# A change to a kernel

A Trainium2 kernel in raw Bass. Each change is traced through the code before it is run; then its result is given, and at the end why.

## The inputs

From the reference program:

~~~python
kernel_name = 'mk_prb_d2_jaxref_r8_1b3f9f'
~~~

The reference program's inputs, by name, type and shape:

~~~text
L0_attn_seq: float32 [4, 256, 256]
L0_attn_w_norm: float32 [256]
L0_attn_w_qkv: float32 [256, 6144]
L0_attn_w_out: float32 [2048, 256]
L0_attn_pm: float32 [2, 32, 16, 64]
L0_ffn_weight: float32 [256, 256]
L0_ffn_bias: float32 [256]
L0_ffn_ln_gamma: float32 [256]
L0_ffn_ln_beta: float32 [256]
L1_attn_w_qkv: float32 [2560, 256]
L1_attn_w_o: float32 [256, 2048]
L1_ffn_w_fc: float32 [1024, 256]
L1_ffn_w_proj: float32 [256, 1024]
~~~

## The kernel

This version passes the check below. Parts that the changes do not touch are left out, as marked.

~~~python
from contextlib import ExitStack
import numpy as np
import concourse.bass as bass
from concourse import mybir
F32 = mybir.dt.float32
F32R = mybir.dt.float32r
BF16 = mybir.dt.bfloat16
ALU = mybir.AluOpType
ACT = mybir.ActivationFunctionType
AX = mybir.AxisListType
P = 128
B, SEQ, DIM = 4, 256, 256
KC = DIM // P
H, DH = 32, 64
HKV = 4
# ... lines 16 to 25 left out
ITS = B * HKV
UNITS = 6
# ... lines 28 to 49 left out
def build(nc, seq, w_qkv0, w_out0, pm, w_ffn0, bias0, w_qkv1, w_o1, w_fc, w_proj, vec, const, out):
    with ExitStack() as ctx:
        def sb(name, shape, dt=F32):
            return ctx.enter_context(nc.sbuf_tensor(name, shape, dt))
        def sem(name):
            return ctx.enter_context(nc.semaphore(name))
        bank = [ctx.enter_context(nc.psum_tensor(f"bank{i}", [P, 512], F32)) for i in range(8)]
# ... lines 57 to 63 left out
        tok = sb("tok", [P, 5, 8])
        fstat = sb("fstat", [P, 8, 12])
        fmv = sb("fmv", [P, 8, 2])
        ffac = sb("ffac", [P, 8, 8])
# ... lines 68 to 70 left out
        wscale = sb("wscale", [P, 4])
# ... lines 72 to 79 left out
        def at(name, offset, shape, dt=F32):
            ends[0] = max(ends[0], offset + 4 * int(np.prod(shape[1:])))
            return nc.alloc_sbuf_tensor_at(name, shape, dt, offset=base + offset)
        K = 1024
        y0 = at("y0", 0, [P, B, 2, DIM])
        qkvT = [at(f"qkvT_{w}", 20 * K * i, [P, KC, QKV1], F32R) for i, w in enumerate(("hi", "lo"))]
        xT = [at(f"xT_{w}", 40 * K + 8 * K * i, [P, KC, B * SEQ], F32R) for i, w in enumerate(("hi", "lo"))]
        fcT = at("fcT", 56 * K, [P, KC, FF], F32R)
        projT = at("projT", 64 * K, [P, FF // P, DIM], F32R)
        woT = [at(f"woT_{w}", 72 * K + 16 * K * i, [P, HC, DIM], F32R) for i, w in enumerate(("hi", "lo"))]
        nat_qkv = at("nat_qkv", 20 * K, [P, KC, QKV1])
        nat_fc = at("nat_fc", 56 * K, [P, KC, FF])
        nat_proj = at("nat_proj", 64 * K, [P, FF // P, DIM])
        nat_o = at("nat_o", 88 * K, [P, HC, DIM])
        wq0T = at("wq0T", 104 * K, [P, HC, DIM])
        wout0 = at("wout0", 120 * K, [P, HC, DIM])
        y1 = at("y1", 104 * K, [P, B, 2, DIM])
        ffn_h = [at(f"ffn_h{t}", k * K, [P, FF]) for t, k in enumerate((112, 116, 128, 132, 104, 108, 112, 116))]
        oT = [at(f"oT_{w}", (148 + 4 * j) * K, [P, 4, SEQ], F32R) for j, w in enumerate(("hi", "lo"))]
        q_hi = [at(f"q_hi{i}", k * K, [P, HG // 2, SEQ], F32R) for i, k in enumerate((168, 104))]
        k_pad = [at(f"k_pad{i}", k * K, [P, HKV, 2, P], F32R) for i, k in enumerate((184, 108))]
        qT = [at(f"qT{i}", 120 * K + 8 * K * i, [P, HG, SEQ], F32R) for i in range(2)]
# ... lines 102 to 106 left out
        yT_full = at("yT_full", 156 * K, [P, B, 512])
        split_hi = at("split_hi", 156 * K, [P, 2, SEQ], F32R)
        split_lo = at("split_lo", 158 * K, [P, 2, 2, SEQ], F32R)
        rope_a = at("rope_a", 164 * K, [P, 2, SEQ])
        rope_b = at("rope_b", 166 * K, [P, 2, SEQ])
        kT = [at(f"kT{i}", k * K, [P, HKV, 2, SEQ], F32R) for i, k in enumerate((172, 140))]
# ... lines 113 to 116 left out
        small = at("small", 149 * K, [P, 4, 2 * H * B])
        m0 = at("m0", 153 * K, [2 * H + 1, DIM])
        gT = at("gT", 154 * K, [2 * H, DIM])
        g0 = at("g0", 155 * K, [P, KC, 2 * H])
        xrT = at("xrT", 172 * K, [P, KC, B * P])
        probT0 = at("probT0", 176 * K, [2 * H + 1, B * P])
        nat_ffn0 = at("nat_ffn0", 178 * K, [P, KC, DIM])
        ffn0T = at("ffn0T", 178 * K, [P, KC, DIM], F32R)
# ... lines 125 to 130 stand in the diff
        ld = {n: sem("ld_" + n) for n in ("x", "cst", "vec", "bias", "pm", "ffn0", "o", "fc", "proj", "rope")}
        ld_wq0 = [sem(f"ld_wq0_{i}") for i in range(WQ0_PIECES)]
        ld_wout = [sem(f"ld_wout_{i}") for i in range(WQ0_PIECES)]
# ... lines 134 to 139 stand in the diff
        y0_done, y1_done = sem("y0_done"), sem("y1_done")
# ... lines 141 to 148 stand in the diff
        s0_full, s0_out = sem("s0_full"), sem("s0_out")
        e_in, e_out, prob0, p0_T, p0_done = sem("e_in"), sem("e_out"), sem("prob0"), sem("p0_T"), sem("p0_done")
        o0_full, o0_added = sem("o0_full"), sem("o0_added")
        y1_T, y1_hi, y1_lo = sem("y1_T"), sem("y1_hi"), sem("y1_lo")
        f_fac, f_fc, f_gelu, f_norm, f_y, f_T, f_hi, f_lo, f_out, f_add = (
            sem("f_" + n) for n in ("fac", "fc", "gelu", "norm", "y", "T", "hi", "lo", "out", "add"))
        full = {6: sem("full6"), 7: sem("full7")}
        out_full, out_added = sem("out_full"), sem("out_added")
        v_zero, pad_zero = sem("v_zero"), sem("pad_zero")
        raw_done, rope_done, split_done = sem("raw_done"), sem("rope_done"), sem("split_done")
        turn_landed = [sem(f"turn_landed{i}") for i in range(2)]
        placed = [sem(f"placed{i}") for i in range(2)]
        s_full, s_max, s_exp, t_full, t_hi, t_lo, pv_done = (sem(n) for n in
                                                             ("s_full", "s_max", "s_exp", "t_full", "t_hi", "t_lo", "pv_done"))
        v_hi, v_done, rs_done, s_norm, o_hi, o_done = sem("v_hi"), sem("v_done"), sem("rs_done"), sem("s_norm"), sem("o_hi"), sem("o_done")
        stored = sem("stored")
        block = ctx.enter_context(nc.Block())
        BANK_O, BANK_OUT = 4, 5
        BANKS_S = (0, 1, 7)
        TILES = 8
        STEPS = TILES + 2
        def of_batch(it):
            return it // HKV, it % HKV
        def fills_at(it, u):
            b, g = of_batch(it)
            if u == 3 and it + 2 < ITS:
                return [("q", it + 2, 0)]
            if u == 0 and it + 1 < ITS:
                return [("q", it + 1, 1)]
            if u == 4 and g == 1 and b + 1 < B:
                return [("k", b + 1)]
            if u == 4 and g == 2 and b + 1 < B:
                return [("v", b + 1)]
            return []
        FILLS_IN = {0: [("k", 0)], 1: [("q", 0, 0)], 3: [("q", 0, 1)], 4: [("v", 0)], 6: [("q", 1, 0)]}
# ... lines 184 to 187 left out
        FILL = ([f for step in sorted(FILLS_IN) for f in FILLS_IN[step]]
# ... lines 189 to 192 left out
        BLOCKS = [f for f in FILL if f[0] in ("q", "k")]
# ... lines 194 to 204 left out
        def emptied(engine, f):
            if f[0] == "v":
                engine.wait_ge(v_done, f[1] + 1)
            else:
                engine.wait_ge(raw_done, BLOCK[f] + 1)
# ... lines 210 to 245 left out
        def _(sp):
            sp.dma_start(pmT[:, :, :, :], pm[:, 0:2, :, :]).then_inc(ld["pm"], 16)
            piece = HC // WQ0_PIECES
            sp.dma_start(x[:, :, :, :], seq.rearrange("b (p e) d -> p b e d", e=2)).then_inc(ld["x"], 16)
            for i in range(WQ0_PIECES):
                own = slice(piece * i, piece * i + piece)
                sp.dma_start(wq0T[:, own, :], w_qkv0[:, own, :]).then_inc(ld_wq0[i], 16)
                if i == 1:
                    sp.dma_start(cst[:, 0:C_QC], const[:, 0:C_QC]).then_inc(ld["cst"], 16)
            sp.dma_start(nat_ffn0[:, :, :], w_ffn0).then_inc(ld["ffn0"], 16)
            sp.dma_start(nat_fc[:, :, :], w_fc).then_inc(ld["fc"], 16)
            for i in range(WQ0_PIECES):
                own = slice(piece * i, piece * i + piece)
                sp.dma_start(wout0[:, own, :], w_out0[:, own, :]).then_inc(ld_wout[i], 16)
            sp.dma_start(nat_proj[:, :, :], w_proj).then_inc(ld["proj"], 16)
            for i, own in enumerate((slice(2048, QKV1), slice(0, 1024))):
                sp.dma_start(nat_qkv[:, :, own], w_qkv1[:, :, own]).then_inc(ld_qkv[i], 16)
            sp.dma_start(cst[:, C_QC:C_ALL], const[:, C_QC:C_ALL]).then_inc(ld["rope"], 16)
            sp.dma_start(nat_qkv[:, :, 1024:2048], w_qkv1[:, :, 1024:2048]).then_inc(ld_qkv[2], 16)
            sp.dma_start(nat_o[:, :, :], w_o1).then_inc(ld["o"], 16)
            rows = out.rearrange("b (p e) d -> p b e d", e=2)
            def turn_halves(n):
                sp.wait_ge(raw_done, n + 1)
                if n >= 2:
                    sp.wait_ge(rope_done, rotated(n - 2))
                for h in range(2):
                    sp.dma_start(turned[h:P:2, n % 2, :], raw[1 - h:P:2, n % 2, :]).then_inc(turn_landed[n % 2], 16)
            def place_heads(n):
                what, *which = BLOCKS[n]
                sp.wait_ge(split_done, n + 1)
                if what == "q":
                    it, half = which
                    if it == 1:
                        sp.wait_ge(f_T, 2 * 4)
                    if it >= 2:
                        sp.wait_ge(s_full, (it - 2) * UNITS + 3 * half + 3)
                else:
                    b = which[0]
                    if b >= 2:
                        sp.wait_ge(s_full, (b - 1) * HKV * UNITS)
                for w in range(2):
                    own = slice(DH * w, DH * w + DH)
                    low = split_lo[own, n % 2, :, :].bitcast(F32)
                    if what == "q":
                        high = q_hi[it % 2][own, 2 * half:2 * half + 2, :].bitcast(F32)
                    else:
                        high = split_hi[own, :, :].bitcast(F32)
                    for s, src in enumerate((high, low)):
                        if what == "q":
                            sp.dma_start(qT[it % 2][DH * s:DH * s + DH, 4 * half + w:4 * half + 4:2, :].bitcast(F32), src).then_inc(placed[n % 2], 16)
                        else:
                            for z in range(2):
                                sp.dma_start(kT[b % 2][DH * z:DH * z + DH, w:HKV:2, s, :].bitcast(F32), src).then_inc(placed[n % 2], 16)
                    if what == "k":
                        for z in range(2):
                            sp.dma_start(k_pad[b % 2][DH * z:DH * z + DH, w:HKV:2, z, :].bitcast(F32), low[:, :, 0:P]).then_inc(placed[n % 2], 16)
            turn_halves(0)
            for n in range(len(BLOCKS)):
                if n + 1 < len(BLOCKS):
                    turn_halves(n + 1)
                place_heads(n)
                if BLOCKS[n][0] == "q" and BLOCKS[n][2] == 1 and BLOCKS[n][1] in (7, 11, 15):
# ... lines 308 to 316 stand in the diff
            act.dma_start(m0[2 * H:2 * H + 1, :], bias0.rearrange("(a n) -> a n", a=1)).then_inc(ld["bias"], 16)
            act.wait_ge(blk_done, 1)
            nc.scalar.activation(table_use[:, 0:1], table_use[:, 1:2], ACT.Exp)
            def sign(n, w, out, done):
                act.wait_ge(tern_in, n + 1)
                nc.scalar.activation(out, w, ACT.Sign, bias=neg_magic[:, 0:1]).then_inc(done, 1)
            act.wait_ge(g_full, 1)
            nc.scalar.activation(gT[:, :], bank[6][0:2 * H, 0:DIM], ACT.Copy).then_inc(gT_done, 1)
            act.wait_ge(ld["vec"], 16)
            def turned_x(b):
                return bank[b][:, :].rearrange("p (k t) -> p k t", k=KC)
            def keys_x(b):
                act.wait_ge(yT_in, b + 1)
                for k in range(KC):
                    ins = nc.scalar.activation(xrT[:, k, P * b:P * b + P], turned_x(b)[:, k, P:2 * P], ACT.Identity,
                                               scale=vecs[:, 2, k:k + 1])
                ins.then_inc(xr_done, 1)
            def whole_x(b):
                for k in range(KC):
# ... lines 336 to 341 stand in the diff
            nc.scalar.activation(g0[:, :, :], bank[4][:, 0:P].rearrange("p (k n) -> p k n", k=KC), ACT.Copy).then_inc(g_done, 1)
            keys_x(2)
            keys_x(3)
# ... lines 345 to 354 stand in the diff
            act.wait_ge(m_full, 1)
            nc.scalar.activation(m0[0:2 * H, :], bank[7][0:2 * H, 0:DIM], ACT.Copy).then_inc(m_done, 1)
            def weight_hi(n):
                what, j = W_UNITS[n]
# ... lines 359 to 362 left out
                nat, hi, _ = unit_places(n)
                nc.scalar.activation(hi, nat, ACT.Copy).then_inc(w_hi, 1)
            def weights_hi(first, end):
                for n in range(first, end):
# ... lines 367 to 376 stand in the diff
                for k in range(KC):
                    ins = nc.scalar.activation(xT[0][:, k, SEQ * b:SEQ * b + SEQ].rearrange("p (t e) -> p t e", e=2),
                                               ps[:, k, :, :], ACT.Copy)
                ins.then_inc(y1_hi, 1)
            def empty(fills):
                for f in fills:
                    if f[0] != "v":
# ... lines 384 to 387 left out
                        nc.scalar.activation(raw[:, n % 2, :], ps[:, :], ACT.Copy).then_inc(raw_done, 1)
            def gelu(t):
                act.wait_ge(f_fc, t + 1)
                if t % 2 == 0:
                    act.wait_ge(f_fac, t // 2 + 1)
                for half in range(2):
                    ins = nc.scalar.activation(ffn_h[t][:, 512 * half:512 * half + 512],
                                               bank[2 * (t % 2) + half][:, :], ACT.Gelu, scale=ffac[:, t, 0:1])
                ins.then_inc(f_gelu, 1)
            def hidden_hi(t, half):
                if 0 <= t < TILES:
                    act.wait_ge(f_T, 2 * t + half + 1)
                    nc.scalar.activation(hT[t % 2][0][:, 4 * half:4 * half + 4, :],
                                         hidden_bank(half)[:, :].rearrange("p (k n) -> p k n", k=4),
                                         ACT.Copy).then_inc(f_hi, 1)
            def probs(n):
# ... lines 404 to 406 left out
                first = unit_columns(u).start
                for j in range(heads):
                    own = score_bank(n)[:, wide * j:wide * j + wide]
                    ins = nc.scalar.activation(own, own, ACT.Exp, bias=neg_max[it % 2][:, first + j:first + j + 1],
                                               accum_out=sums[it % 2][:, first + j:first + j + 1])
                ins.then_inc(s_exp, 1)
            def probs_T(n):
# ... lines 414 to 416 left out
                nc.scalar.activation(probT[0][:, n % 4, :], bank[2 + n % 2][:, :], ACT.Copy).then_inc(t_hi, 1)
            def heads_hi(it, i):
                act.wait_ge(pv_done, it * 4 + i + 1)
                nc.scalar.activation(group_place(it, i)[0], group_bank(), ACT.Copy).then_inc(o_hi, 1)
# ... lines 421 to 440 left out
            for step in range(STEPS):
# ... lines 442 to 454 left out
                if step == WCOL_STEP:
                    act.wait_ge(wcol_full, 1)
                    nc.scalar.activation(wcol[:, :], bank[6][:, 0:DIM], ACT.Copy).then_inc(wcol_done, 1)
                if step == WCOL_STEP - 2:
                    act.wait_ge(ld["cst"], 16)
                    act.wait_ge(lo0_done, B)
                    nc.scalar.activation(ones_r[:, :], cst[:, C_ONE:C_ONE + P], ACT.Copy).then_inc(ones_done, 1)
# ... lines 462 to 470 left out
        def _(pool):
# ... lines 472 to 476 left out
            for par in range(2):
                own = v[par][:, :].rearrange("p (n d) -> p n d", d=DH)[:, 0:33:2, :]
                pool.memset(own.bitcast(F32), 0.0).then_inc(v_zero, 1)
            pool.wait_ge(zeroed, 3)
            def pad(i):
                for z in range(2):
                    own = k_pad[i][DH * (1 - z):DH * (1 - z) + DH, :, z, :]
                    pool.memset(own.bitcast(F32), 0.0).then_inc(pad_zero, 1)
# ... lines 485 to 491 left out
            def own(ins, n):
                ins.then_inc(rope_done, 1)
                pool.wait_ge(rope_done, n)
            root(tok[:, 0:1, :], 1)
            root(tok[:, 4:5, :], 2)
# ... lines 497 to 500 left out
            def weights_lo(first, end):
                for n in range(first, end):
                    weight_lo(n)
            def batch_root(b):
                own = slice(2 * b, 2 * b + 2)
                root(tok[:, 0:2, own], b + 3)
                pool.wait_ge(root_out, b + 3)
                pool.tensor_tensor(tok[:, 3, own], tok[:, 3, own], tok[:, 0, own], ALU.mult).then_inc(nb_done, 1)
# ... lines 509 to 512 left out
            ins.then_inc(const_done, 1)
            for b in range(B):
                pool.wait_ge(x_hi, b + 1)
                at = slice(SEQ * b, SEQ * b + SEQ)
                pool.tensor_tensor(xT[1][:, :, at], yT_full[:, b, :].rearrange("p (k t) -> p k t", k=KC),
# ... lines 518 to 530 stand in the diff
            batch_root(3)
            normal1(3)
            made = [0]
            def own_done(ins):
                made[0] += 1
                own(ins, made[0])
            def rope_products(n):
                at = C_KC if BLOCKS[n][0] == "k" else C_QC
                cos, sin = (cst[:, a:a + SEQ].rearrange("p (j t) -> p j t", j=1).to_broadcast([P, 2, SEQ]) for a in (at, at + SEQ))
                whole, half = (t[:, n % 2, :].rearrange("p (j t) -> p j t", j=2) for t in (raw, turned))
# ... lines 541 to 543 left out
                pool.tensor_tensor(rope_a[:, :, :], whole, cos, ALU.mult)
                pool.wait_ge(turn_landed[n % 2], 32 * (n // 2 + 1))
                own_done(pool.tensor_tensor(rope_b[:, :, :], half, sin, ALU.mult))
            def rope_sums(n):
# ... lines 548 to 552 left out
                else:
                    _, it, part = BLOCKS[n]
                    hi = q_hi[it % 2][:, 2 * part:2 * part + 2, :]
                    if it >= 2:
                        pool.wait_ge(s_full, (it - 2) * UNITS + 3 + part)
# ... lines 558 to 563 stand in the diff
            tile_root(0)
            weights_lo(3, 4)
            tile_root(1)
            rope_products(0)
            tile_root(2)
# ... lines 569 to 582 left out
            pool.wait_ge(root_out, TILES + B + 2)
            pad(1)
            rope_products(3)
            rope_sums(3)
            weights_lo(8, 10)
            for n in range(4, len(BLOCKS)):
# ... lines 589 to 594 stand in the diff
            def link(ins):
                count[0] += 1
                ins.then_inc(s_dve, 1)
                dve.wait_ge(s_dve, count[0])
            def ask(dst, src, eps):
                dve.tensor_scalar(dst, src, eps, None, ALU.add).then_inc(root_in, 1)
            def layer_stats(tiles):
                for t in tiles:
                    ins = dve.bn_stats(stats[:, t, :], x[:, t // 2, t % 2, :])
                link(ins)
                for t in tiles:
                    ins = dve.bn_aggr(mv[:, t, :], stats[:, t, :])
                link(ins)
            r, c, ms, rc, f1 = (tok[:, i, :] for i in (0, 1, 2, 0, 4))
            mean, var = mv[:, :, 0], mv[:, :, 1]
# ... lines 610 to 616 left out
            for w, blk in enumerate((blk_k, blk_v)):
                own = blk[:, :].rearrange("p (c n) -> p c n", n=68)
                for s in range(2):
                    rows = slice(DH * s, DH * s + DH)
                    ins = dve.tensor_copy(own[rows, :, 2 * s:2 * s + 2], pmT[rows, :, w, :].rearrange("p j c -> p c j"))
# ... lines 622 to 624 left out
            dve.tensor_scalar(rc, var, 1.0 + EPS_LN, EPS_LN * EPS_LN, ALU.mult, ALU.add).then_inc(root_in, 1)
            link(dve.tensor_scalar(ms, var, EPS_LN, None, ALU.add))
            link(dve.reciprocal(ms, ms))
            link(dve.tensor_tensor(ms, ms, var, ALU.mult))
            link(dve.tensor_scalar(c, ms, EPS_LN, None, ALU.add))
            link(dve.reciprocal(c, c))
            link(dve.tensor_scalar(ms, ms, EPS_RMS, None, ALU.add))
            dve.tensor_tensor(f1, ms, c, ALU.mult).then_inc(root_in, 1)
            dve.wait_ge(root_out, 1)
            for t in range(8):
                ins = dve.tensor_scalar(y0[:, t // 2, t % 2, :], x[:, t // 2, t % 2, :], mean[:, t:t + 1], rc[:, t:t + 1],
                                        ALU.subtract, ALU.mult)
# ... lines 637 to 639 left out
            dve.tensor_reduce(wsum[:, 0:1], nat_ffn0[:, :, :], AX.XY, ALU.add, apply_absolute_value=True).then_inc(sum_in, 1)
            dve.wait_ge(ld["fc"], 16)
            dve.tensor_reduce(wsum[:, 1:2], nat_fc[:, :, :], AX.XY, ALU.add, apply_absolute_value=True).then_inc(sum_in, 1)
            def rounded(w, inverse):
                dve.tensor_scalar(w, w, inverse, MAGIC, ALU.mult, ALU.add).then_inc(tern_in, 1)
            dve.wait_ge(s0_full, 1)
            dve.wait_ge(root_out, 2)
            for b in range(B):
                at = slice(2 * H * b, 2 * H * b + 2 * H)
                ins = dve.tensor_scalar(small[:, 3, at], bank[6][:, at], f1[:, 2 * b + 1:2 * b + 2], DH ** -0.5, ALU.mult, ALU.mult)
            ins.then_inc(s0_out, 1)
            dve.wait_ge(s0_out, 1)
            pair = small[:, :, :].rearrange("p w (n j) -> p w n j", j=2)
            top = small[:, 2, 0:H * B]
            link(dve.tensor_tensor(top, pair[:, 3, :, 0], pair[:, 3, :, 1], ALU.max))
# ... lines 655 to 677 stand in the diff
                return dve.reciprocal(winv[:, n:n + 1], winv[:, n:n + 1])
            dve.wait_ge(sum_out, 2)
            link(weight_scale(1, bank[5][:, 1:2]))
            rounded(nat_fc[:, :, :], winv[:, 1:2])
            def add0(b):
                dve.wait_ge(o0_full, b + 1)
                dve.tensor_tensor(x[:, b, :, :], x[:, b, :, :], out0_bank(b)[:, :].rearrange("p (e n) -> p e n", e=2),
                                  ALU.add).then_inc(o0_added, 1)
            def stats1(b):
                dve.wait_ge(o0_added, b + 1)
                layer_stats((2 * b, 2 * b + 1))
# ... lines 689 to 703 stand in the diff
                for k in range(KC):
                    at = slice(SEQ * b, SEQ * b + SEQ)
                    ins = dve.tensor_tensor(xT[1][:, k, at].rearrange("p (t e) -> p t e", e=2), ps[:, k, :, :],
                                            xT[0][:, k, at].bitcast(F32).rearrange("p (t e) -> p t e", e=2), ALU.subtract)
                ins.then_inc(y1_lo, 1)
            add0(0)
# ... lines 710 to 718 stand in the diff
            dve.wait_ge(scaled, 1)
            def hidden_stats(t):
                dve.wait_ge(f_gelu, t + 1)
                dve.bn_stats(fstat[:, t, 0:6], ffn_h[t][:, 0:512])
                link(dve.bn_stats(fstat[:, t, 6:12], ffn_h[t][:, 512:1024]))
                link(dve.bn_aggr(fmv[:, t, :], fstat[:, t, :]))
# ... lines 725 to 731 stand in the diff
                dve.tensor_scalar(ffac[:, t, 4:5], ffac[:, t, 3:4], fmv[:, t, 0:1], -1.0, ALU.mult, ALU.mult).then_inc(f_norm, 1)
            def hidden_lo(t, half):
                dve.wait_ge(f_hi, 2 * t + half + 1)
                dve.tensor_tensor(hT[t % 2][1][:, 4 * half:4 * half + 4, :], hidden_bank(half)[:, :].rearrange("p (k n) -> p k n", k=4),
                                  hT[t % 2][0][:, 4 * half:4 * half + 4, :].bitcast(F32), ALU.subtract).then_inc(f_lo, 1)
            def ffn_add(t):
                dve.wait_ge(f_out, t + 1)
                part = x[:, t // 2, t % 2, :]
                dve.scalar_tensor_tensor(part, bank[5][:, 0:DIM], ffac[:, t, 3:4], part, ALU.mult, ALU.add).then_inc(f_add, 1)
            def values(b):
                if b < 2:
                    dve.wait_ge(v_zero, b + 1)
                val = filled_by(dve, ("v", b))[:, :].rearrange("p (c g d) -> p c g d", c=2, g=HKV)
# ... lines 745 to 758 left out
            def normalise(n):
                dve.wait_ge(s_exp, n + 1)
                _, heads, _, wide = unit_heads(n % UNITS)
                own = unit_columns(n % UNITS)
                par = n // UNITS % 2
                dve.reciprocal(rsum[par][:, own], sums[par][:, own]).then_inc(rs_done, 1)
                dve.wait_ge(rs_done, n + 1)
                share = rsum[par][:, own].rearrange("p (h k) -> p h k", k=1).to_broadcast([P, heads, wide])
# ... lines 767 to 769 left out
                dve.tensor_tensor(a, e, share, ALU.mult).then_inc(s_norm, 1)
            def probs_lo(n):
                dve.wait_ge(t_hi, n + 1)
                hi, lo = (w[:, n % 4, :] for w in probT)
                dve.tensor_tensor(lo, bank[2 + n % 2][:, :], hi.bitcast(F32), ALU.subtract).then_inc(t_lo, 1)
            def heads_lo(it, i):
                dve.wait_ge(o_hi, it * 4 + i + 1)
                hi, lo = group_place(it, i)
                dve.tensor_tensor(lo, group_bank(), hi.bitcast(F32), ALU.subtract).then_inc(o_done, 1)
            def add_out(b):
                dve.wait_ge(out_full, b + 1)
# ... lines 781 to 795 stand in the diff
                    maxima(n)
                if 1 <= n < N_UNITS + 1:
                    normalise(n - 1)
                if 2 <= n < N_UNITS + 2:
# ... lines 800 to 808 left out
            hidden_scale(1)
            for step in range(1, STEPS):
                t = step - 1
                if t < TILES:
# ... lines 813 to 816 left out
                if t < TILES:
# ... lines 818 to 821 left out
                if step in (1, 2):
                    hidden_scale(step + 1)
                empty(FILLS_IN.get(step, ()))
                for n in SLOTS_AT.get(step, ()):
# ... lines 826 to 832 stand in the diff
                for j, a in enumerate(blocks):
                    ins = pe.transpose(ps[:, P * j:P * j + P], a, ident)
                return ins
            ones = cst[:, C_ONE:C_ONE + P]
            def g_products(i):
                pe.wait_ge(ld_wq0[i], 16)
                for c in range(4 * i, 4 * i + 4):
                    ins = pe.matmul(bank[6][0:2 * H, 0:DIM], blk_k[:, 64 * c:64 * c + 64], wq0T[:, c, :], start=c == 0, stop=c == HC - 1)
                if i == WQ0_PIECES - 1:
                    ins.then_inc(g_full, 1)
            def m_products(i):
                pe.wait_ge(ld_wout[i], 16)
                for c in range(4 * i, 4 * i + 4):
                    ins = pe.matmul(bank[7][0:2 * H, 0:DIM], blk_v[:, 64 * c:64 * c + 64], wout0[:, c, :], start=c == 0, stop=c == HC - 1)
                if i == WQ0_PIECES - 1:
                    ins.then_inc(m_full, 1)
# ... lines 849 to 854 left out
            def keep_busy(b, count):
                for _ in range(count):
                    pe.matmul(bank[b][:, :], idle_in[:, 0:P], idle_in[:, :], start=True, stop=True)
# ... lines 858 to 862 left out
            for b in range(B):
# ... lines 864 to 866 left out
                transposes(bank[b], [y0[:, b, e, P * k:P * k + P] for k in range(KC) for e in range(2)]).then_inc(yT_in, 1)
                if b == 1:
                    pe.wait_ge(gT_done, 1)
                    for k in range(KC):
                        ins = pe.transpose(bank[4][:, 2 * H * k:2 * H * k + 2 * H], gT[:, P * k:P * k + P], cst[0:2 * H, C_ID:C_ID + 2 * H])
                    ins.then_inc(g_T, 1)
            m_products(0)
            pe.wait_ge(g_done, 1)
            for b in range(B):
                pe.wait_ge(xr_done, b + 1)
                for k in range(KC):
                    ins = pe.matmul(bank[6][:, 2 * H * b:2 * H * b + 2 * H], xrT[:, k, P * b:P * b + P], g0[:, k, :],
                                    start=k == 0, stop=k == KC - 1)
            ins.then_inc(s0_full, 1)
            sum_up(0, bank[5][:, 0:1])
            sum_up(1, bank[5][:, 1:2])
            m_products(1)
            m_products(2)
            def ffn_0(b):
                if b == 0:
                    pe.wait_ge(tern0, 1)
                    pe.wait_ge(full_done, B)
                if b == 2:
                    pe.wait_ge(tern_in, 2)
                pe.wait_ge(lo0_done, b + 1)
                for e in range(2):
                    for k in range(KC):
                        for s in range(2):
                            col = SEQ * b + P * e
                            pe.matmul(out0_bank(b)[:, DIM * e:DIM * e + DIM], xT[s][:, k, col:col + P], ffn0T[:, k, :],
                                      start=e == 0 and k == 0 and s == 0, stop=False, skip_group_check=True)
            def attention_0(b):
                for e in range(2):
                    p = probT0[:, P * b:P * b + P] if e else cst[0:2 * H + 1, C_EVEN:C_EVEN + P]
                    ins = pe.matmul(out0_bank(b)[:, DIM * e:DIM * e + DIM], p, m0[:, :], start=False, stop=e == 1,
                                    skip_group_check=True)
# ... lines 903 to 908 stand in the diff
                    pe.wait_ge(y1_lo, 2)
# ... lines 910 to 920 stand in the diff
            pe.wait_ge(ld["bias"], 16)
            attention_0(0)
            ffn_0(1)
            attention_0(1)
# ... lines 925 to 929 left out
            sum_up(2, bank[3][:, 0:1])
            def fc(t):
                if t >= 2:
                    pe.wait_ge(f_gelu, t - 1)
                elif t == 0:
# ... lines 935 to 939 left out
                col = SEQ * (t // 2) + t % 2
                for half in range(2):
                    n = 0
                    for k in range(KC):
                        for s in range(2):
                            ins = pe.matmul(bank[2 * (t % 2) + half][:, :], xT[s][:, k, col:col + 2 * P - 1:2],
                                            fcT[:, k, 512 * half:512 * half + 512], start=n == 0, stop=n == 3)
                            n += 1
                ins.then_inc(f_fc, 1)
            def hidden_T(t, half):
                pe.wait_ge(f_gelu, t + 1)
                if t:
                    pe.wait_ge(f_lo, 2 * t + half - 1)
                elif half:
                    pe.wait_ge(y1_lo, 1)
                transposes(hidden_bank(half), [ffn_h[t][:, P * k:P * k + P] for k in range(4 * half, 4 * half + 4)]).then_inc(f_T, 1)
            def proj(t):
                pe.wait_ge(f_lo, 2 * t + 2)
                if t >= 1:
                    pe.wait_ge(f_add, t)
# ... lines 960 to 969 left out
            def column_sums():
                emptied(pe, ("v", 0))
                pe.wait_ge(tern_proj, 2)
                pe.wait_ge(ones_done, 1)
                for c in range(FF // P):
                    ins = pe.matmul(bank[6][:, 0:DIM], ones_r[:, :], projT[:, c, :], start=c == 0, stop=c == FF // P - 1)
                ins.then_inc(wcol_full, 1)
# ... lines 977 to 983 left out
            def project_heads(f, b, cols):
                place = next_place(f)
                if f[1] < HKV:
                    pe.wait_ge(w_lo, W_AT["qkvT", cols // 256] + 1)
                if f == ("k", 0):
                    pe.wait_ge(o0_added, B)
                if f == ("q", 0, 1):
                    pe.wait_ge(y1_lo, B)
                if f == ("q", 1, 0):
                    pe.wait_ge(wcol_done, 1)
# ... lines 994 to 1001 left out
                ins.then_inc(full[place], 1)
            def project_values(f, b):
                place = next_place(f)
# ... lines 1005 to 1015 left out
                ins.then_inc(full[place], 1)
# ... lines 1017 to 1025 left out
            def scores(n):
# ... lines 1027 to 1034 left out
                elif n == 0:
                    pe.wait_ge(f_gelu, TILES - 1)
                elif n == 2:
                    pe.wait_ge(f_lo, 2 * TILES)
# ... lines 1039 to 1052 left out
            def prob_T(n):
# ... lines 1054 to 1056 left out
                elif n == 0:
                    pe.wait_ge(f_gelu, TILES)
                else:
                    pe.wait_ge(f_lo, 2 * TILES)
                transposes(bank[2 + n % 2], [prob[n % 3][:, P * j:P * j + P] for j in range(4)]).then_inc(t_full, 1)
            def heads_out(it, i):
# ... lines 1063 to 1067 left out
                if g == 0 and i == 0:
                    emptied(pe, ("v", b))
                chunks = len(GROUPS[i])
                m, last = 0, 2 * 3 * chunks - 1
                for odd in range(2):
                    for k in range(chunks):
                        for w, s in W:
                            z = 2 * ((2 * g + k) * 2 + w) + 1 - odd
                            if chunks == 1:
                                p = probT[s][:, units[0] % 4, :].rearrange("p (h q) -> p h q", q=P)[:, odd:4:2, :]
                            else:
                                at_unit = units[0] % 4
                                p = probT[s][:, at_unit:at_unit + 2, P * (2 * odd + k):P * (2 * odd + k) + P]
# ... lines 1081 to 1087 stand in the diff
                    if b == 0:
                        pe.wait_ge(f_add, TILES)
                    else:
# ... lines 1091 to 1104 stand in the diff
                if n < N_UNITS:
                    scores(n)
                if 2 <= n < N_UNITS + 2:
                    prob_T(n - 2)
                if group_at(n):
# ... lines 1110 to 1116 stand in the diff
                t = step - 1
                if 0 <= t < TILES:
                    hidden_T(t, 0)
                    hidden_T(t, 1)
                if step < TILES:
                    fc(step)
                if step < B - 1:
                    turn_tokens(step + 1)
                if t >= 1:
                    proj(t - 1)
                fill(FILLS_IN.get(step, ()))
                if step == WCOL_STEP:
                    column_sums()
                for n in SLOTS_AT.get(step, ()):
# ... lines 1131 to 1136 stand in the diff
_VECS = ["L0_ffn_ln_gamma", "L0_ffn_ln_beta", "L0_attn_w_norm"]
def laid_out(name, a):
    def by_rows(w):
        return w.reshape(-1, P, w.shape[-1]).transpose(1, 0, 2)
    if name == "L1_attn_w_qkv":
        turned = (H + HKV) * DH
# ... lines 1143 to 1152 left out
def kernel(**inputs):
# ... lines 1154 to 1161 left out
    arrays["vec_dram"] = np.ascontiguousarray(np.stack([np.asarray(inputs[n]).reshape(KC, P) for n in _VECS]).transpose(2, 0, 1))
    args.append(nc.dram_tensor("vec_dram", (P, len(_VECS), KC), F32, kind="ExternalInput").ap())
    arrays["const_dram"] = constants()
    args.append(nc.dram_tensor("const_dram", (P, C_ALL), F32, kind="ExternalInput").ap())
    args.append(nc.dram_tensor("out_0_dram", (B, SEQ, DIM), F32, kind="ExternalOutput").ap())
# ... lines 1167 to 1169 left out
~~~

## The check

Each version is built for the chip and then run in the instruction-level simulator with its race detector on. The run must end, and the outputs must be finite and agree with the reference within bounds. A version can fail by a data race, a semaphore race, a deadlock, NaN or inf, wrong values, a read of memory that it has not written, or a refusal by the build. The simulator fills memory that was never written with NaN and refuses most reads of bytes that still belong to an earlier tile.

## Change 1, to the kernel above

~~~diff
--- before.py
+++ after.py
@@ -125,6 +125,7 @@
         pmT = at("pmT", 184 * K, [P, 2, 2, HC])
         ones_r = at("ones_r", 162 * K, [P, P], F32R)
         wcol = at("wcol", 163 * K, [P, DIM])
+        mean_out = at("mean_out", 204 * K + 512, [P, DIM])
         idle_in = at("idle_in", 136 * K, [P, 512], BF16)
         abs_out = at("abs_out", 164 * K, [P, FF // P * DIM])
         assert base + ends[0] <= nc.sbuf_usable_end, (base, ends[0], nc.sbuf_usable_end)
@@ -134,6 +135,8 @@
         ld_qkv = [sem(f"ld_qkv_{i}") for i in range(3)]
         s_dve = sem("s_dve")
         yT_in, full_done, x_hi, xr_done = sem("yT_in"), sem("full_done"), sem("x_hi"), sem("xr_done")
+        y1_even = sem("y1_even")
+        out_part, last_added = sem("out_part"), sem("last_added")
         w_hi, w_lo = sem("w_hi"), sem("w_lo")
         root_in, root_out = sem("root_in"), sem("root_out")
         const_done = sem("const_done")
@@ -141,8 +144,8 @@
         sum_in, sum_out, proj_sum, scaled = sem("sum_in"), sem("sum_out"), sem("proj_sum"), sem("scaled")
         tern0, tern_fc, tern_proj = sem("tern0"), sem("tern_fc"), sem("tern_proj")
         lo0_done, idle_ready = sem("lo0_done"), sem("idle_ready")
-        tern_in, nb_done, ones_done, wcol_full, wcol_done, f_mean = (
-            sem(n) for n in ("tern_in", "nb_done", "ones_done", "wcol_full", "wcol_done", "f_mean"))
+        tern_in, nb_done, ones_done, wcol_full, wcol_done, f_share, f_mean = (
+            sem(n) for n in ("tern_in", "nb_done", "ones_done", "wcol_full", "wcol_done", "f_share", "f_mean"))
         zeroed, blk_zero, blk_done = sem("zeroed"), sem("blk_zero"), sem("blk_done")
         gT_done, g_T = sem("gT_done"), sem("g_T")
         g_full, g_done, m_full, m_done = sem("g_full"), sem("g_done"), sem("m_full"), sem("m_done")
@@ -308,9 +311,10 @@
                     b = BLOCKS[n][1] // HKV - 1
                     sp.wait_ge(out_added, b + 1)
                     sp.dma_start(rows[:, b, :, :], x[:, b, :, :]).then_inc(stored, 16)
-            sp.wait_ge(out_added, B)
-            sp.dma_start(rows[:, B - 1, :, :], x[:, B - 1, :, :]).then_inc(stored, 16)
-            sp.wait_ge(stored, 16 * B)
+            for e in range(2):
+                sp.wait_ge(last_added, e + 1)
+                sp.dma_start(rows[:, B - 1, e, :], x[:, B - 1, e, :]).then_inc(stored, 16)
+            sp.wait_ge(stored, 16 * (B + 1))
         @block.scalar
         def _(act):
             act.dma_start(vecs[:, :, :], vec).then_inc(ld["vec"], 16)
@@ -336,6 +340,10 @@
                     ins = nc.scalar.activation(yT_full[:, b, 256 * k:256 * k + 256], turned_x(b)[:, k, :], ACT.Identity,
                                                bias=vecs[:, 1, k:k + 1], scale=vecs[:, 0, k:k + 1])
                 ins.then_inc(full_done, 1)
+            def high_part(b):
+                act.wait_ge(full_done, b + 1)
+                nc.scalar.activation(xT[0][:, :, SEQ * b:SEQ * b + SEQ],
+                                     yT_full[:, b, :].rearrange("p (k t) -> p k t", k=KC), ACT.Copy).then_inc(x_hi, 1)
             keys_x(0)
             keys_x(1)
             act.wait_ge(g_T, 1)
@@ -345,10 +353,14 @@
             whole_x(0)
             whole_x(1)
             whole_x(2)
+            high_part(0)
+            high_part(1)
             act.wait_ge(e_in, 1)
             nc.scalar.activation(small[:, 1, :], small[:, 0, :], ACT.Exp).then_inc(e_out, 1)
             whole_x(3)
             sign(0, nat_ffn0[:, :, :], ffn0T[:, :, :], tern0)
+            high_part(2)
+            high_part(3)
             nc.scalar.activation(table_use[:, 0:1], table_use[:, 1:2], ACT.Gelu)
             act.wait_ge(p0_T, 1)
             nc.scalar.activation(probT0[0:2 * H, :], bank[4][0:2 * H, :], ACT.Copy).then_inc(p0_done, 1)
@@ -367,10 +379,9 @@
                     weight_hi(n)
             def normal1(b):
                 act.wait_ge(nb_done, b + 1)
-                for t in (2 * b, 2 * b + 1):
-                    ins = nc.scalar.activation(y1[:, b, t % 2, :], x[:, b, t % 2, :], ACT.Identity, bias=tok[:, 3, t:t + 1],
-                                               scale=tok[:, 0, t:t + 1])
-                ins.then_inc(y1_done, 1)
+                t = 2 * b
+                nc.scalar.activation(y1[:, b, 0, :], x[:, b, 0, :], ACT.Identity, bias=tok[:, 3, t:t + 1],
+                                     scale=tok[:, 0, t:t + 1]).then_inc(y1_even, 1)
             def tokens_hi(b):
                 act.wait_ge(y1_T, b + 1)
                 ps = y1_bank(b)[:, :].rearrange("p (k e t) -> p k t e", k=KC, e=2)
@@ -518,13 +529,16 @@
                                    xT[0][:, :, at].bitcast(F32), ALU.subtract).then_inc(lo0_done, 1)
             def normal1(b):
                 pool.wait_ge(nb_done, b + 1)
-                for t in (2 * b, 2 * b + 1):
-                    ins = pool.tensor_scalar(y1[:, b, t % 2, :], x[:, b, t % 2, :], tok[:, 0, t:t + 1], tok[:, 3, t:t + 1],
+                for e in range(0 if b >= 2 else 1, 2):
+                    t = 2 * b + e
+                    ins = pool.tensor_scalar(y1[:, b, e, :], x[:, b, e, :], tok[:, 0, t:t + 1], tok[:, 3, t:t + 1],
                                              ALU.mult, ALU.add)
                 ins.then_inc(y1_done, 1)
             weights_lo(0, 1)
             batch_root(0)
+            normal1(0)
             batch_root(1)
+            normal1(1)
             weights_lo(1, 3)
             batch_root(2)
             normal1(2)
@@ -558,6 +572,15 @@
                 pool.tensor_tensor(hi, a, z, ALU.add)
                 own_done(pool.tensor_tensor(a, a, z, ALU.add))
                 pool.tensor_tensor(lo, a, hi.bitcast(F32), ALU.subtract).then_inc(split_done, 1)
+            def mean_part(t):
+                if t == 0:
+                    pool.wait_ge(wcol_done, 1)
+                pool.wait_ge(f_add, t + 1)
+                pool.wait_ge(f_norm, t + 1)
+                part, share = x[:, t // 2, t % 2, :], mean_out[:, :]
+                pool.tensor_scalar(share, wcol[:, :], ffac[:, t, 4:5], None, ALU.mult).then_inc(f_share, 1)
+                pool.wait_ge(f_share, t + 1)
+                pool.tensor_tensor(part, part, share, ALU.add).then_inc(f_mean, 1)
             def tile_root(t):
                 root(ffac[:, t:t + 1, 1:2], t + B + 3)
             pool.wait_ge(ld["rope"], 16)
@@ -589,6 +612,8 @@
                 rope_products(n)
                 rope_sums(n)
                 weights_lo(min(n + 6, len(W_UNITS)), min(n + 7, len(W_UNITS)))
+                if n >= 10 and n % 2 == 0 and n < 10 + 2 * TILES:
+                    mean_part((n - 10) // 2)
         @block.vector
         def _(dve):
             count = [0]
@@ -655,23 +680,16 @@
             for j in range(2):
                 ins = dve.tensor_tensor(pair[:, 0, :, j], pair[:, 3, :, j], top, ALU.subtract)
             ins.then_inc(e_in, 1)
-            def high_part(b):
-                dve.wait_ge(full_done, b + 1)
-                dve.tensor_copy(xT[0][:, :, SEQ * b:SEQ * b + SEQ],
-                                yT_full[:, b, :].rearrange("p (k t) -> p k t", k=KC)).then_inc(x_hi, 1)
             dve.wait_ge(sum_out, 2)
             link(dve.tensor_scalar(winv[:, 0:1], bank[5][:, 0:1], 1.0 / (DIM * DIM), 1e-5, ALU.mult, ALU.add))
             link(dve.reciprocal(winv[:, 0:1], winv[:, 0:1]))
             rounded(nat_ffn0[:, :, :], winv[:, 0:1])
-            high_part(0)
             dve.wait_ge(e_out, 1)
             link(dve.tensor_tensor(top, pair[:, 1, :, 0], pair[:, 1, :, 1], ALU.add))
             link(dve.reciprocal(top, top))
             for j in range(2):
                 ins = dve.tensor_tensor(pair[:, 3, :, j], pair[:, 1, :, j], top, ALU.mult)
             ins.then_inc(prob0, 1)
-            for b in range(1, B):
-                high_part(b)
             def weight_scale(n, ps):
                 link(dve.tensor_scalar(wscale[:, n:n + 1], ps, 1.0 / (DIM * FF), None, ALU.mult))
                 link(dve.tensor_scalar(winv[:, n:n + 1], wscale[:, n:n + 1], EPS_BIT, None, ALU.add))
@@ -689,15 +707,21 @@
                 own = slice(2 * b, 2 * b + 2)
                 link(dve.tensor_scalar(r[:, own], var[:, own], EPS_LN, None, ALU.add))
                 link(dve.reciprocal(ms[:, own], r[:, own]))
-                link(dve.tensor_tensor(ms[:, own], ms[:, own], var[:, own], ALU.mult))
+                for t in (2 * b, 2 * b + 1):
+                    ins = dve.tensor_scalar(ms[:, t:t + 1], ms[:, t:t + 1], var[:, t:t + 1], None, ALU.mult)
+                link(ins)
                 dve.tensor_scalar(tok[:, 3, own], mean[:, own], -1.0, None, ALU.mult)
                 ask(c[:, own], ms[:, own], EPS_BIT)
             def hidden_scale(b):
                 dve.wait_ge(root_out, b + 3)
                 own = slice(2 * b, 2 * b + 2)
                 link(dve.reciprocal(f1[:, own], ms[:, own]))
-                link(dve.tensor_tensor(f1[:, own], f1[:, own], ms[:, own], ALU.mult))
-                dve.scalar_tensor_tensor(ffac[:, own, 0], c[:, own], wscale[:, 1:2], f1[:, own], ALU.mult, ALU.mult).then_inc(f_fac, 1)
+                for t in (2 * b, 2 * b + 1):
+                    ins = dve.tensor_scalar(f1[:, t:t + 1], f1[:, t:t + 1], ms[:, t:t + 1], None, ALU.mult)
+                link(ins)
+                for t in (2 * b, 2 * b + 1):
+                    ins = dve.tensor_scalar(ffac[:, t, 0:1], c[:, t:t + 1], wscale[:, 1:2], f1[:, t:t + 1], ALU.mult, ALU.mult)
+                ins.then_inc(f_fac, 1)
             def tokens_lo(b):
                 dve.wait_ge(y1_hi, b + 1)
                 ps = y1_bank(b)[:, :].rearrange("p (k e t) -> p k t e", k=KC, e=2)
@@ -710,9 +734,9 @@
             stats1(0)
             add0(1)
             stats1(1)
-            hidden_scale(0)
             add0(2)
             tokens_lo(0)
+            hidden_scale(0)
             add0(3)
             dve.wait_ge(sum_out, 3)
             weight_scale(2, bank[3][:, 0:1]).then_inc(scaled, 1)
@@ -725,7 +749,7 @@
                 fm, fv = fmv[:, t, 0:1], fmv[:, t, 1:2]
                 ask(ffac[:, t, 1:2], fv, EPS_BIT)
                 link(dve.reciprocal(ffac[:, t, 2:3], fv))
-                link(dve.tensor_tensor(ffac[:, t, 2:3], ffac[:, t, 2:3], fv, ALU.mult))
+                link(dve.tensor_scalar(ffac[:, t, 2:3], ffac[:, t, 2:3], fv, None, ALU.mult))
             def hidden_factors(t):
                 dve.wait_ge(root_out, t + B + 3)
                 link(dve.tensor_scalar(ffac[:, t, 3:4], ffac[:, t, 1:2], ffac[:, t, 2:3], wscale[:, 2:3], ALU.mult, ALU.mult))
@@ -781,15 +805,7 @@
                 dve.wait_ge(f_mean, 2 * b + 2)
                 dst = x[:, b, :, :]
                 dve.tensor_tensor(dst, dst, bank[BANK_OUT][:, :].rearrange("p (e n) -> p e n", e=2), ALU.add).then_inc(out_added, 1)
-            def mean_part(t):
-                if t == 0:
-                    dve.wait_ge(wcol_done, 1)
-                dve.wait_ge(f_add, t + 1)
-                part = x[:, t // 2, t % 2, :]
-                dve.scalar_tensor_tensor(part, wcol[:, :], ffac[:, t, 4:5], part, ALU.mult, ALU.add).then_inc(f_mean, 1)
             def slot(n):
-                if 6 <= n < 6 + TILES:
-                    mean_part(n - 6)
                 if n % (HKV * UNITS) == UNITS and n > HKV * UNITS:
                     add_out(n // (HKV * UNITS) - 1)
                 if n < N_UNITS:
@@ -826,7 +842,11 @@
                     slot(n)
             for n in range(sum(map(len, SLOTS_AT.values())), N_UNITS + 3):
                 slot(n)
-            add_out(B - 1)
+            dve.wait_ge(f_mean, TILES)
+            for e in range(2):
+                dve.wait_ge(out_part, e + 1)
+                dst = x[:, B - 1, e, :]
+                dve.tensor_tensor(dst, dst, bank[BANK_OUT][:, DIM * e:DIM * e + DIM], ALU.add).then_inc(last_added, 1)
         @block.tensor
         def _(pe):
             def transposes(ps, blocks):
@@ -903,6 +923,8 @@
                 ins.then_inc(o0_full, 1)
             def turn_tokens(b):
                 pe.wait_ge(y1_done, b + 1)
+                if b < 2:
+                    pe.wait_ge(y1_even, b + 1)
                 if b == 1:
                     pe.wait_ge(o0_added, 3)
                 if b == 2:
@@ -910,11 +932,11 @@
                 if b == 3:
                     emptied(pe, ("q", 0, 0))
                 transposes(y1_bank(b), [y1[:, b, e, P * k:P * k + P] for k in range(KC) for e in range(2)]).then_inc(y1_T, 1)
+            m_products(3)
             pe.wait_ge(prob0, 1)
             for b in range(B):
                 ins = pe.transpose(bank[4][0:2 * H, P * b:P * b + P], small[:, 3, 2 * H * b:2 * H * b + 2 * H], ident)
             ins.then_inc(p0_T, 1)
-            m_products(3)
             ffn_0(0)
             pe.wait_ge(p0_done, 1)
             pe.wait_ge(m_done, 1)
@@ -1081,7 +1103,7 @@
                             ins = pe.matmul(group_bank(), v[b % 2][:, DH * z:DH * z + P], p, start=m == 0, stop=m == last)
                             m += 1
                 ins.then_inc(pv_done, 1)
-            def project_out(it, half):
+            def project_out(it, half, parts=(0, 1)):
                 b, g = of_batch(it)
                 pe.wait_ge(o_done, it * 4 + 2 + 2 * half)
                 if g == 0 and half == 0:
@@ -1091,14 +1113,16 @@
                         pe.wait_ge(out_added, b)
                 if b == 0:
                     pe.wait_ge(w_lo, W_AT["woT", 2 * g + half] + 1)
-                for e in range(2):
+                for e in parts:
                     for s, w in W:
                         for j in (2 * half, 2 * half + 1):
                             first = g == 0 and half == 0 and e == 0 and (s, w) == (0, 0) and j == 0
                             final = g == HKV - 1 and half == 1 and e == 1 and (s, w) == (0, 1) and j == 3
                             ins = pe.matmul(bank[BANK_OUT][:, DIM * e:DIM * e + DIM], oT[s][:, j, e:e + 2 * P - 1:2],
                                             woT[w][:, 4 * g + j, :], start=first, stop=final, skip_group_check=True)
-                if g == HKV - 1 and half == 1:
+                    if it == ITS - 1 and half == 1:
+                        ins.then_inc(out_part, 1)
+                if g == HKV - 1 and half == 1 and b < B - 1:
                     ins.then_inc(out_full, 1)
             def slot(n):
                 it, u = n // UNITS, n % UNITS
@@ -1110,7 +1134,9 @@
                     heads_out(*group_at(n))
                 if n < N_UNITS:
                     fill(fills_at(it, u))
-                if it and u in (1, 5):
+                if it == ITS and u == 1:
+                    project_out(it - 1, 0, (0,))
+                elif it and u in (1, 5):
                     project_out(it - 1, u // 5)
             pe.wait_ge(const_done, 1)
             for step in range(STEPS):
@@ -1131,6 +1157,7 @@
                     slot(n)
             for n in range(sum(map(len, SLOTS_AT.values())), N_UNITS + 3):
                 slot(n)
+            project_out(ITS - 1, 0, (1,))
             project_out(ITS - 1, 1)
 _INS = ["L0_attn_seq", "L0_attn_w_qkv", "L0_attn_w_out", "L0_attn_pm", "L0_ffn_weight", "L0_ffn_bias",
         "L1_attn_w_qkv", "L1_attn_w_o", "L1_ffn_w_fc", "L1_ffn_w_proj"]
~~~

### Trace

**1. The hunks, in order.**
- New SBUF `mean_out` [P, 256] fp32 at `204 * K + 512`.
- New semaphores `y1_even`, `out_part`, `last_added`, `f_share`.
- SP: last batch stored in two halves on `last_added`; final wait `stored >= 16 * (B + 1)`.
- ACT: gains `high_part(b)` (writes `xT[0]`, increments `x_hi`); `normal1` writes only `y1[:, b, 0, :]`, increments `y1_even`.
- Pool: `normal1(0)`, `normal1(1)` write the odd halves; gains `mean_part(t)` (`wcol`, `ffac`, `mean_out`, `x`).
- DVE: loses `high_part` and `mean_part`; small `tensor_tensor` become `tensor_scalar`; `hidden_scale(0)` moves later; the tail adds `bank[BANK_OUT]` by halves on `out_part`.
- PE: `turn_tokens` waits `y1_even`; `m_products(3)` moves up; `project_out` gains `parts`, increments `out_part`, drops `out_full` for b = 3.

**2. `mean_out`.** Bytes 209408 to 210432 above `base`. No printed tensor reaches 204 K; `base` and several tensors are left out, so the total cannot be formed. Pool writes it under this name (`tensor_scalar(share, wcol...)`), then `pool.wait_ge(f_share, t + 1)` precedes the read. The next write of `share` comes two blocks later, behind `own`'s waits on `rope_done`, and all accesses use the same partitions.

**3. Stores.** Three whole-batch stores (it = 7, 11, 15) and two halves: 5 × 16 = 80 = `16 * (B + 1)`. Each half waits `last_added >= e + 1`, incremented once per DVE add. The count agrees.

**4. `high_part` on ACT.** Does it read finished `yT_full`? `whole_x(0..2)` bring `full_done` to 3 before `high_part(0)`, `high_part(1)` wait for 1 and 2; `whole_x(3)` precedes the waits for 3 and 4. `x_hi` has one incrementer, and Pool waits `x_hi >= b + 1`. The operand form, an ACT Copy from SBUF into F32R, is the one of `weight_hi`. A cycle? `high_part(2)`, `high_part(3)` sit behind `sign(0)`, which needs `tern_in >= 1` from `rounded(nat_ffn0...)`, which needs `sum_out >= 2`; `sum_up(0)`, `sum_up(1)` precede `ffn_0` on PE, so the chain is acyclic. The removed DVE waits on `full_done` guarded only the removed copies; the DVE read of `xT[0]` in `tokens_lo` stays behind `y1_hi`.

**5. `y1` split.** b = 0, 1: ACT writes e = 0, Pool writes e = 1 (`range(1, 2)`); b = 2, 3: Pool writes both. `y1_done` is now Pool's alone and counts 1 to 4 in batch order; `y1_even` counts the ACT calls, whose call lines are left out. `turn_tokens(0)` waits both at 1, `turn_tokens(1)` both at 2. Both writers wait `nb_done >= b + 1`, which follows `stats1(b)` and so `o0_added`. `y1` overlays `wq0T`, whose last reader `g_products` is earlier on PE than `o0_full`. Nothing open here.

**6. Pool `mean_part`.** n = 10 gives t = 0, n = 16 gives t = 3, n = 24 gives t = 7. `BLOCKS` holds 32 q blocks and 4 k blocks, so n reaches 35. Waits: `wcol_done >= 1`, `f_add >= t + 1`, `f_norm >= t + 1`; the last covers `ffac[:, t, 4:5]`, written by the instruction that increments `f_norm`. All operands are SBUF, as Pool requires. Deadlock with `add_out(0)`, which waits `f_mean >= 2` at DVE slot 30? Block order: 0 k0, 1-2 q0, 3-4 q1, 5-6 q2, 7-8 q3, 9 k1, 10 (q,4,0), 11 (q,4,1), 12 (q,5,0). Block 12 is filled at it = 3, u = 3, slot 21, before slot 30. `add_out(1)` at slot 54 needs t = 3, n = 16, block (q,7,0), filled at slot 33. Each mean part is reachable in time.

**7. DVE rewrites.** `ms * var`, `f1 * ms` and `(c * wscale) * f1` per column equal the old values. The pointer scalars are [P, 1] fp32 in SBUF. Two instructions on separate columns share one `link`, and `s_dve` counts follow `count`. `hidden_scale(0)` now follows `tokens_lo(0)`, which needs `y1_hi >= 1`; that chain runs through `turn_tokens(0)`, and `f_fac` is first awaited in `gelu(0)`, behind `fc(0)`, which itself reads the `xT` that `tokens_lo(0)` writes.

**8. `m_products(3)`.** It writes `bank[7]`, waits `ld_wout[3]`, and moves past transposes into `bank[4]` only. `m_full` rises earlier; its waiter is unchanged.

**9. The PE tail, by hand.** N_UNITS = 96, slots run to n = 98. At n = 97, it = 16 = ITS, u = 1: `project_out(15, 0, (0,))` adds half 0 into columns 0:256 of `bank[5]`. After the loop `project_out(15, 0, (1,))` adds half 0 into columns 256:512. Then `project_out(15, 1)` waits `o_done >= 64` and runs e = 0: its last matmul increments `out_part` to 1; then e = 1: matmuls into columns 256:512, `out_part` to 2. No `first` occurs at g = 3, so every term is added once and the sums are whole. `out_full` stops at 3, and its waits are at most 3 (`add_out(0..2)` at slots 30, 54, 78).

**10. The DVE tail against it.** `dve.wait_ge(out_part, 1)` releases the read of `bank[BANK_OUT][:, 0:256]`. At that moment PE goes straight into the e = 1 matmuls, which write `bank[BANK_OUT][:, 256:512]`. Is there a wait between them? Inside `for e in parts:` there is no `pe.wait_ge`; the waits stand above the loop, and `last_added` is awaited only by SP. Does DVE wait longer for another reason? Its earlier wait, `f_mean >= 8`, was met near block 24, and its last `heads_lo` precedes `o_done >= 64`, so it stands idle at `out_part`. `bank[5]` is [P, 512] fp32, 2 KiB a partition: one bank, both halves, all 128 partitions on both sides. The Trainium skill, "PSUM — Partial Sum Buffer", states that two engines on one bank and quadrant at once collide even at disjoint columns, with wrong data for the reader, and that guarding goes by bank, not address. The removed `add_out(B - 1)` waited for `out_full`, attached to the last matmul of the whole bank; that guard is gone. The e = 0 read and the e = 1 writes are unordered: a PSUM bank conflict. The e = 1 read, behind `out_part >= 2`, meets no writer.

**11. Weighing.** The space assertion for `mean_out` cannot be summed and would come first at build if it failed; nothing printed shows it failing. Steps 3 to 9 close on their counts and waits. The conflict of step 10 has no ordering edge on any schedule and is met at the tail of the run. The forecast is that the race detector reports the DVE read of `bank[5][:, 0:256]` against the PE writes to `bank[5][:, 256:512]`.

Verdict before the run: it fails with a data race (chance of passing: 14 in 100).

### Result

The version failed with a data race.

~~~text
PsumBankConflict: PSUM bank conflict (core 0): DVE READ(bank5) and the earlier PE WRITE(bank5) both use PSUM bank 5, partitions 0-31, and nothing orders them: the earlier instruction is PE instruction #2773 and engine DVE is only synchronized with PE instructions through #2767.
Prior Instruction I-7016 :  PE Matmult out=[dt.float32@bank5_set+256:[[512, 128], [1, 256]]] in=[dt.float32r@woT_lo_57_set+3840:[[4096, 128], [1, 256]], dt.float32r@oT_hi_73_set+769:[[1024, 128], [2, 128]]] start_tensor_calc=False stop_tensor_calc=True tile_size=(128, 128) tile_position=(0, 0)  update:S[out_part]++1
Current Instruction I-3561 : DVE TensorTensor wait:S[out_part]>=1 out=[dt.float32@x_set+1536:[[2048, 128], [1, 256]]] in=[dt.float32@x_set+1536:[[2048, 128], [1, 256]], dt.float32@bank5_set:[[512, 128], [1, 256]]] op=AluOpType.add  update:S[last_added]++1
~~~

## Trying a fix

Step 10 found this fault. DVE instruction I-3561 reads `bank5` at `S[out_part]>=1`, ordered only through PE #2767, while PE #2773 (I-7016) writes `bank5_set+256` and raises `out_part` later. Both DVE reads need `out_part` at 2, PE's last write to the bank.

~~~diff
--- before.py
+++ after.py
@@ -844,6 +844,6 @@
                 slot(n)
             dve.wait_ge(f_mean, TILES)
+            dve.wait_ge(out_part, 2)
             for e in range(2):
-                dve.wait_ge(out_part, e + 1)
                 dst = x[:, B - 1, e, :]
                 dve.tensor_tensor(dst, dst, bank[BANK_OUT][:, DIM * e:DIM * e + DIM], ALU.add).then_inc(last_added, 1)
~~~

The second increment of `out_part` sits on the last matmul into `bank[BANK_OUT]`, so both DVE reads follow every PE write there. It is raised exactly twice and PE waits for nothing from this tail, so no cycle arises. The half adds, `last_added` and both stores stay. The remaining risk is a second fault that the first hid, such as left-out tensors overlapping `wcol` now that Pool reads it later; that seems small. Chance of passing: 84 in 100.

The patched version passed the check.

The run confirms that the race is gone; the patched version was not run on a chip. With both reads behind the bank's last matmul, the fault is cured. The split adds and stores stay, but the overlap of the first add with the e = 1 matmuls is given up, and the first `out_part` increment no longer releases anything by itself; it only counts towards the wait for 2. "Both DVE reads need `out_part` at 2" is too strong: PE could instead wait for `last_added` before e = 1.

## Why change 1 failed

The message reports two different engines that use one bank and quadrant with nothing to order them; the Trainium skill, "PSUM — Partial Sum Buffer", has the chip's rule: two different engines that access one bank and quadrant at the same time collide, even at disjoint columns.

A chip would be harmed when the accesses overlap: that page reports `PSUM_COLLISION`, status 1004 and mostly wrong reads (not run).

The trace in hindsight. Step 10 decided it. Step 6 is false in "7-8 q3, 9 k1": `fills_at` gives `("k", 1)` at it = 1, u = 4, before `("q", 3, 1)` at it = 2, u = 0, so in slot order the blocks are 7 (q,3,0), 8 k1, 9 (q,3,1). Blocks 12 and 16 and slots 21 and 33 stand. Steps 5, 6, 9 and 10 rested on left-out lines: ACT's `normal1` calls, the order of `FILL`, `N_UNITS` = 96, and the place of the last `heads_lo`. The space doubt of steps 2 and 11 is settled: the version built and ran to its tail. The patched version passed, so no second fault lay behind the first in this check.

To carry over. When a change lets one engine read part of a PSUM result while matmuls still write the rest, check whether both parts lie in one 2 KiB bank and quadrant. If they do, the reader must wait on the bank's last matmul, or PE must hold the later part until the read is done, or the later part must go to another bank or quadrant.
